# A change to a kernel

A Trainium2 kernel in raw Bass. Each change is traced through the code before it is run; then its result is given, and at the end why.

## The inputs

The reference program's inputs, by name, type and shape:

~~~text
x: float32 [512, 768]
src: int32 [8704]
dst: int32 [8704]
edge_type_3: int32 [8704]
edge_type_4: int32 [8704]
L0_gnn_W1: float32 [768, 6144]
L0_gnn_a_src1: float32 [8, 768]
L0_gnn_a_dst1: float32 [8, 768]
L0_gnn_b1: float32 [6144]
L0_gnn_W2: float32 [6144, 768]
L0_gnn_a_src2: float32 [1, 768]
L0_gnn_a_dst2: float32 [1, 768]
L0_gnn_b2: float32 [768]
L1_gnn_W1: float32 [3, 768, 768]
L1_gnn_q1: float32 [768, 4]
L1_gnn_k1: float32 [768, 4]
L1_gnn_b1: float32 [768]
L1_gnn_W2: float32 [3, 768, 768]
L1_gnn_q2: float32 [768, 1]
L1_gnn_k2: float32 [768, 1]
L1_gnn_b2: float32 [768]
L2_gnn_W1: float32 [4, 768, 768]
L2_gnn_root1: float32 [768, 768]
L2_gnn_b1: float32 [768]
L2_gnn_W2: float32 [4, 768, 768]
L2_gnn_root2: float32 [768, 768]
L2_gnn_b2: float32 [768]
L2_gnn_W3: float32 [4, 768, 768]
L2_gnn_root3: float32 [768, 768]
L2_gnn_b3: float32 [768]
L3_gnn_W1: float32 [768, 768]
L3_gnn_b1: float32 [768]
L3_gnn_W2: float32 [768, 768]
L3_gnn_b2: float32 [768]
~~~

## The kernel

This version passes the check below. Parts that the changes do not touch are left out, as marked.

~~~python
from contextlib import ExitStack
import concourse.bass as bass
import numpy as np
from concourse import mybir
F32 = mybir.dt.float32
F32R = mybir.dt.float32r
BF16 = mybir.dt.bfloat16
F16 = mybir.dt.float16
I16 = mybir.dt.int16
I32 = mybir.dt.int32
ALU = mybir.AluOpType
ACT = mybir.ActivationFunctionType
P = 128
N = 512
D = 768
E = 8704
NB = N // P
# ... lines 18 to 22 left out
REL4 = 4
# ... lines 24 to 33 left out
def early_loads(nc, ctx):
    early = ctx.enter_context(nc.sbuf_tensor("early", [P, NB * D + 8 * HW], F32))
# ... lines 36 to 44 left out
    ident = ctx.enter_context(nc.sbuf_tensor("ident", [P, P], F32))
    return {"early": (early, raw_in, res_in), "stores": (stored, last_stored), "counted": counted, "total_stored": total_stored, "ident": ident, "wkq": wkq, "kq_cols": kq_cols, "hidden_bias": hidden_bias}
def split_early(early):
    acc = early[:, 0:NB * D].rearrange("p (m f) -> p m f", m=NB)
    w_raw = early[:, NB * D:NB * D + 6 * HW].rearrange("p (t a f) -> p t a f", t=3, a=2)
    hv = early[:, NB * D + 6 * HW:NB * D + 8 * HW].rearrange("p (a f) -> p a f", a=2)
    return acc, w_raw, hv
# ... lines 52 to 71 left out
def count_and_weigh(nc, shared, x, weights, attn1, bias_rows, counts, masks, flag):
    edges, wkq, hidden_bias = shared["edges"], shared["wkq"], shared["hidden_bias"]
    with ExitStack() as ctx:
        def sb(name, shape, dt):
            return ctx.enter_context(nc.sbuf_tensor(name, shape, dt))
        def sem(name):
            return ctx.enter_context(nc.semaphore(name))
        early, raw_in, res_in = shared["early"]
        ident_f = shared["ident"]
# ... lines 81 to 84 left out
        with nc.sbuf_tensor("chunk_hot", [P, CH, CW], F16) as chunk_hot:
# ... lines 86 to 111 left out
        with nc.sbuf_tensor("slot_hot", [P, CH, P], F16) as slot_hot:
# ... lines 113 to 117 left out
        with nc.sbuf_tensor("fields_hot", [P, CH, 2, CW], F16) as fields_hot:
# ... lines 119 to 133 left out
        with nc.sbuf_tensor("past", [1, BUCKETS - 1, CW], F32) as past:
# ... lines 135 to 144 left out
        ps = ctx.enter_context(nc.psum_tensor("count_ps", [P, 8, N], F32))
# ... lines 146 to 197 left out
        def _(sp):
# ... lines 199 to 209 left out
            acc, w_raw, _ = split_early(early)
            sp.wait_ge(wt_turned, 6)
            sp.dma_start(acc, x).then_inc(res_in, 16)
# ... lines 213 to 515 left out
WEIGHT_BLOCKS = 2 * HEADS0 + 2 * REL3 + 3 * (REL4 + 1) + 2
# ... lines 517 to 540 left out
def graph_layers(nc, shared, x, weights, attn0, attn1, attn2, bias_cols, bias_rows, counts, masks, flag, kept, out):
# ... lines 542 to 544 left out
    with ExitStack() as ctx:
        def sb(name, shape, dt):
            return ctx.enter_context(nc.sbuf_tensor(name, shape, dt))
        def sem(name):
            return ctx.enter_context(nc.semaphore(name))
        with nc.sbuf_tensor("last_raw", [P, WT_PIECES, 2, HW], F32) as last_raw:
            pass
        cols_x = sb("cols_x", [P, 2, KB, N], F32R)
        with nc.sbuf_tensor("second_resid", [P, 2, KB * N], F32) as second_resid:
            pass
        wide = [sb("wide0", [P, 2, KB * N], F32R)]
        with nc.sbuf_tensor("first_resid", [P, 2, KB * N], F32) as first_resid:
            pass
        wide += [sb("wide1", [P, 2, KB * N], F32R)]
        with nc.sbuf_tensor("mask_rows", [P, REL3, NB, N], BF16) as mask_rows:
            pass
        wide += [sb("wide2", [P, 2, KB * N], F32R)]
        with nc.sbuf_tensor("fourth_parts", [P, 4, NB, N], I16) as fourth_parts:
# ... lines 563 to 570 left out
        acc, w_raw, hv = split_early(early)
# ... lines 572 to 579 left out
        ident = shared["ident"]
# ... lines 581 to 615 left out
        scale_bc = multi[:, 1024:].rearrange("p (r n) -> p r n", r=REL4)
        y_tiles = [yt[:, 0], yt[:, 1], multi[:, 2560:2560 + N]]
        acc_flat = acc.rearrange("p m f -> p (m f)")
# ... lines 619 to 637 left out
        ps = ctx.enter_context(nc.psum_tensor("ps", [P, 8, N], F32))
# ... lines 639 to 692 left out
        row_done = sem("row_done")
        row_read = sem("row_read")
# ... lines 695 to 717 left out
        acc_ready = sem("acc_ready")
# ... lines 719 to 722 left out
        cnt_in = sem("cnt_in")
# ... lines 724 to 741 left out
        def _(sp):
# ... lines 743 to 762 left out
            sp.dma_start(count16[0], counts[TOTAL]).then_inc(cnt_in, 16)
# ... lines 764 to 777 left out
            sp.dma_start(counts[REL4 - 1], parts4[:, 0]).then_inc(last_stored, 16)
# ... lines 779 to 790 left out
        def _(pool):
# ... lines 792 to 806 left out
            def probability_low(t):
                r, s = t // NB, t % NB
                pool.wait_ge(x_hi, 140 + t + 1)
                low_of(prob_sets[r % 2][:, 1, s, :], y_ring[t % 3], prob_sets[r % 2][:, 0, s, :]).then_inc(x_lo, 1)
            def relation_low(first_tile, first_pass, ahead=None):
                for r in range(REL3):
                    for u in range(8):
                        n, m = u // 4, u % 4
                        part = slice(n * HW, (n + 1) * HW)
                        if ahead is not None and (r, u) == (REL3 - 1, 7):
                            ahead()
                        pool.wait_ge(tile_copied, first_tile + 8 * r + u + 1)
                        low_of(rows[r][:, 1, m, part], hv[:, m % 2], rows[r][:, 0, m, part]).then_inc(rows_low, 1)
                        if m == 3 and first_pass + 2 * r + n not in (39, 44, 45):
                            weights_low(n, 3 * (first_pass + 2 * r + n))
            weights_low(1, 3)
            with pool.Fori(1, 17) as i:
                for slot in range(2):
                    weights_low(slot, i * 6 + 3 * slot)
            relation_low(64, 34)
            items = relational_items()
            for i, (h, s, c) in enumerate(items):
                if i < EARLY_TILES:
                    continue
                pool.wait_ge(x_hi, W_AT + i + 1)
                if i == EARLY_TILES or c is not None or items[i - 1][2] is not None:
                    pool.wait_ge(x_lo, W_AT + i)
                if c is None:
                    low_of(prob[:, 1, s % 4, :], y_ring1[i % 3], prob[:, 0, s % 4, :]).then_inc(x_lo, 1)
                    if (h, s) == (HEADS1 - 1, REL3 * NB - 1):
                        weights_low(1, 3 * 39)
                        pool.wait_ge(w_low, 3 * 40)
                else:
                    f, part = PIECES[2 * h + c]
                    low_of(cols_x[part, 1, f, :], y_ring1[i % 3][part], cols_x[part, 0, f, :]).then_inc(x_lo, 1)
            relation_low(88, 40, ahead=lambda: probability_low(0))
            for t in range(1, REL3 * NB):
                probability_low(t)
                if t == 2 * NB - 1:
                    weights_low(0, 3 * 44)
                    weights_low(1, 3 * 45)
            for i in range(8):
                m, part = i // 2, slice(i % 2 * HW, (i % 2 + 1) * HW)
                pool.wait_ge(acc_scaled, i + 1)
                nc.gpsimd.tensor_tensor(acc[:, m, part], acc[:, m, part], resid1[:, m, part], ALU.add).then_inc(resid_added, 1)
            with pool.Fori(23, PASSES // 2) as i:
                for slot in range(2):
                    weights_low(slot, i * 6 + 3 * slot)
        @block.tensor
        def _(pe):
            def product(j, m, left, free, value, turned=None, ready=None):
                if free is not None:
                    pe.wait_ge(free, value)
                for k in range(KB):
                    if turned is not None and m == 0:
                        pe.wait_ge(turn_lo, turned + k + 1)
                    if ready is not None:
                        pe.wait_ge(ready[0], ready[1] + k + 1)
                    if m == 0 and k % 2 == 0:
                        pe.wait_ge(w_low, j * 3 + (k // 2 + 1))
                    for a, b in ((0, 0), (0, 1), (1, 0)):
                        mm = nc.tensor.matmul(ps[:, m, 0:HW], left[:, a, k, m * P:(m + 1) * P], w_pair[:, slot_of[0], b, k, :],
                                              start=(k == 0 and a + b == 0), stop=(k == KB - 1 and a == 1))
                mm.then_inc(prod_done, 1)
            slot_of = [0]
            def turn_small(table, width):
                for m in range(NB):
                    mm = nc.tensor.transpose(ps[0:width, 6, m * P:(m + 1) * P], table[:, m, :], ident[:])
                mm.then_inc(misc_done, 1)
            def turn_source():
                for m in range(NB):
                    mm = nc.tensor.transpose(ps[0:2, 6, m * P:(m + 1) * P], kc[:, 0, m, :], ident[:])
                mm.then_inc(misc_done, 1)
            def spread_source():
                nc.tensor.matmul(ps[:, 7, :], ones[0:2, :], q_rows[0:2, :], start=True, stop=True).then_inc(misc_done, 1)
            def spread_uv():
# ... lines 883 to 896 stand in the diff
            turn(0, free=(last_read, middle_read))
            def turn_weights(g, base=0):
                if g >= 2:
                    pe.wait_ge(wt_copied, base + g - 1)
                for unit in range(2 * g, 2 * g + 2):
                    i, ft = unit // 3, unit % 3
                    if ft == 0 and base == 0:
                        pe.wait_ge(wt_in[i % 4], 16 * (i // 4 + 1))
                    raw = last_raw[:, i] if base else wt_raw[:, i % 4]
                    for a in range(2):
                        column = (unit % 2) * 2 * P + a * P
                        mm = nc.tensor.transpose(ps[:, 4 + g % 2, column:column + P], raw[:, a, ft * P:(ft + 1) * P], ident[:])
                mm.then_inc(wt_turned, 1)
            def weigh_weights(g, base=0):
                pe.wait_ge(wt_copied, base + g + 1)
                for unit in range(2 * g, 2 * g + 2):
                    i, ft = unit // 3, unit % 3
                    _, t, n = piece_at(i)
                    column = (t % 2) * 2 * P
                    end = n == 1 and ft == 2
                    mm = nc.tensor.matmul(ps[0:8, t // 2, column:column + 2 * P], kq_cols[:, 3 * n + ft, :],
                                          wt_cols[g % 2][:, (unit % 2) * 2 * P:(unit % 2 + 1) * 2 * P],
                                          start=(n == 0 and ft == 0), stop=end)
                    if end and t == 2:
                        mm.then_inc(wk_done, 1)
            def late_weights():
                for g in range(WT_GROUPS + 1):
                    if g == 1:
                        pe.wait_ge(rows_ready, 14)
                    if g < WT_GROUPS:
                        turn_weights(g)
                    if g >= 1:
                        weigh_weights(g - 1)
            def turn_late_weights():
                pe.wait_ge(rows_ready, 16)
                pe.wait_ge(wk_lo, 1)
                for k in range(KB):
                    for a in range(2):
                        column = 8 * (2 * k + a)
                        mm = nc.tensor.matmul(ps[:, 3, column:column + 8], wk_row[:, a, k * P:(k + 1) * P], sel[0:8, 0:8],
                                              start=True, stop=True)
                mm.then_inc(wk_turned, 1)
            def head(h, parity, j_rows, j_out, with_next, with_last):
                if with_next:
                    for u in range(8):
                        n, m = u // 4, u % 4
                        slot_of[0] = n
                        if n == 0:
                            if with_last:
                                pe.wait_ge(acc_added, h * 8 + (m - 3))
                            product(j_rows, m, cols_x, rows_ready, h * 8 + (4 + m + 1))
                        else:
                            product(j_rows + 1, m, cols_x, rows_ready, h * 8 + (8 + m + 1))
                        if u == (0 if with_last else 1):
                            pe.wait_ge(kc_ready, h + 1)
                            if with_last:
                                pe.wait_ge(rd_done, h)
                            turn_source()
                        elif u == (1 if with_last else 2):
                            if not with_last:
                                pe.wait_ge(flag_ready, 1)
                            pe.wait_ge(q_ready, h * 2 + 1)
                            if with_last:
                                pe.wait_ge(x_pre, h * 10)
                            spread_source()
                        elif u == 6:
                            pe.wait_ge(uv_ready, h + 1)
                            turn_small(uvc_of[0], 4)
                        elif u == 7:
                            pe.wait_ge(q_ready, h * 2 + 2)
                            spread_uv()
                if with_last:
                    out_product(h - 1, j_out, tile_copied if with_next else None, None if with_next else h)
                else:
                    late_weights()
                pe.wait_ge(x_lo, h * 10 + 4)
# ... lines 973 to 986 left out
            def out_product(x_head, j, before, small_of=None):
                if before is tile_copied:
                    pe.wait_ge(x_lo, x_head * 10 + 10)
                for u in range(8):
                    n, m = u // 4, u % 4
                    slot_of[0] = n
                    if n == 0 and before is tile_copied:
                        product(j, m, cols_y[0], rows_ready, x_head * 8 + (16 + 4 + m + 1))
                    else:
                        product(j + n, m, cols_y[0], acc_added, x_head * 8 + (4 + m + 1 if n == 0 else 8 + m + 1),
                                ready=(x_lo, x_head * 10 + 4) if u == 0 and before is not tile_copied else None)
                    if small_of is not None:
# ... lines 999 to 1032 left out
            nc.tensor.transpose(ps[0:1, 7, 0:P], most[:], ident[:]).then_inc(most_turned, 1)
# ... lines 1034 to 1067 left out
            weigh_last(6)
            turn_last(8)
            weigh_last(7)
            weigh_last(8)
            def turn_last_weights():
                pe.wait_ge(wk_hi, 2)
                for k in range(KB):
                    mm = nc.tensor.transpose(ps[:, 4, 8 * k:8 * (k + 1)], hv_rows[0:8, k * P:(k + 1) * P], ident[0:8, 0:8])
                mm.then_inc(wk_turned, 1)
            def row_sums(source, weights_of, x_base, first_sem, first_value, units, small=(), dotted=None, late=None):
                for s in range(NB):
                    pe.wait_ge(x_lo, x_base + s + 1)
                    for m in range(NB):
                        for a in range(2):
                            mm = nc.tensor.matmul(ps[:, 5, 2 * m:2 * m + 2], weights_of[:, a, s, m * P:(m + 1) * P], ones[:, 0:2],
                                                  start=(s + m + a == 0), stop=(s + a == NB), skip_group_check=True)
                    if s == NB - 1:
                        mm.then_inc(misc_done, 1)
                    for m in range(NB):
                        if s == 0:
                            pe.wait_ge(first_sem, first_value + m)
                            if dotted is not None:
                                pe.wait_ge(rows_ready, dotted + m)
                        for a, b in ((0, 0), (0, 1), (1, 0)):
                            mm = nc.tensor.matmul(ps[:, m, 0:HW], weights_of[:, a, s, m * P:(m + 1) * P], source[:, b, s, 0:HW],
                                                  start=(s + a + b == 0), stop=(s == NB - 1 and a == 1), skip_group_check=True)
                        if s == NB - 1:
                            mm.then_inc(row_done, 1)
                    if s in small:
                        small[s]()
                for m in range(NB):
                    pe.wait_ge(row_read, units + m + 1)
                    for s in range(NB):
                        for a, b in ((0, 0), (0, 1), (1, 0)):
                            mm = nc.tensor.matmul(ps[:, m, 0:HW], weights_of[:, a, s, m * P:(m + 1) * P],
                                                  source[:, b, s, HW:D],
                                                  start=(s + a + b == 0), stop=(s == NB - 1 and a == 1))
                    mm.then_inc(row_done, 1)
                    if m == 0 and late is not None:
                        late()
            def block_sums(source, weights_of, x_base, banks, side, before_tile, small=()):
                for i in range(side):
                    before_tile(i)
                for s in range(NB):
                    pe.wait_ge(x_lo, x_base + s + 1)
                    for m in range(NB):
                        for a in range(2):
                            mm = nc.tensor.matmul(ps[:, 5, 2 * m:2 * m + 2], weights_of[:, a, s, m * P:(m + 1) * P], ones[:, 0:2],
                                                  start=(s + m + a == 0), stop=(s + a == NB), skip_group_check=True)
                    if s == NB - 1:
                        mm.then_inc(misc_done, 1)
                    for i in range(side):
                        m, n = i // 2, i % 2
                        for a, b in ((0, 0), (0, 1), (1, 0)):
                            mm = nc.tensor.matmul(ps[:, banks[i], 0:HW], weights_of[:, a, s, m * P:(m + 1) * P],
                                                  source[:, b, s, n * HW:(n + 1) * HW],
                                                  start=(s + a + b == 0), stop=(s == NB - 1 and a == 1), skip_group_check=True)
                        if s == NB - 1:
                            mm.then_inc(row_done, 1)
                    if s in small:
                        small[s]()
                for i in range(side, 2 * NB):
                    m, n = i // 2, i % 2
                    before_tile(i)
                    for s in range(NB):
                        for a, b in ((0, 0), (0, 1), (1, 0)):
                            mm = nc.tensor.matmul(ps[:, banks[i], 0:HW], weights_of[:, a, s, m * P:(m + 1) * P],
                                                  source[:, b, s, n * HW:(n + 1) * HW],
                                                  start=(s + a + b == 0), stop=(s == NB - 1 and a == 1))
                    mm.then_inc(row_done, 1)
            def attention_tile(i):
                if i < 2:
                    pe.wait_ge(acc_added, 69 + FIRST_BANK[i])
                elif i == 4:
                    pe.wait_ge(wk_hi, 2)
                elif i >= 6:
# ... lines 1144 to 1149 stand in the diff
                    pe.wait_ge(kc_ready, kc_count)
                    turn_source()
                else:
                    pe.wait_ge(q_ready, q_count)
                    spread_source()
            def attention_rows():
                pe.wait_ge(wkq_ready, 4)
                for k in range(KB):
                    nc.tensor.matmul(ps[0:48, 6, :], wkq[:, k, :, :].rearrange("p a v -> p (a v)"), cols_x[:, 0, k, :],
                                     start=(k == 0), stop=(k == KB - 1), skip_group_check=True)
                    mm = nc.tensor.matmul(ps[0:24, 6, :], wkq[:, k, 0, :], cols_x[:, 1, k, :],
                                          start=False, stop=(k == KB - 1), skip_group_check=True)
                mm.then_inc(alpha_done, 1)
            def attention_columns():
                for m in range(NB):
                    mm = nc.tensor.matmul(ps[:, 5, 24 * m:24 * (m + 1)], alpha[0:112, m * P:(m + 1) * P], sel[0:112, :],
                                          start=True, stop=True)
                mm.then_inc(alpha_cols, 1)
            def spread_relation(i):
                r, h = i // HEADS1, i % HEADS1
                if i >= 2:
                    pe.wait_ge(max_done, 9 + i - 1)
                v = 8 * r + h
                nc.tensor.matmul(ps[:, (7, 4)[i % 2], :], sel[0:112, v:v + 1].to_broadcast([112, P]), alpha[0:112, :],
                                 start=True, stop=True).then_inc(spread_done, 1)
            def turn_all_uv():
                pe.wait_ge(uv_ready, 10)
                for m in range(NB):
                    mm = nc.tensor.transpose(ps[0:48, 6, m * P:(m + 1) * P], uvc[:, 48 * m:48 * (m + 1)], ident[:])
                mm.then_inc(misc_done, 24)
            def spread_one(g, w):
                v = 2 * g + w
                return nc.tensor.matmul(ps[:, 6 + g % 2, :], sel[0:48, v:v + 1].to_broadcast([48, P]), alpha[0:48, :],
                                        start=True, stop=True)
            def spread_v(g):
                if g >= 2:
                    pe.wait_ge(x_pre, tile_at((g - 2) // REL3, (g - 2) % REL3 * NB + NB - 1) + 1)
                spread_one(g, 1).then_inc(v_done, 1)
            def spread_u(g):
                pe.wait_ge(vb_ready, 10 + g)
                spread_one(g, 0).then_inc(u_done, 1)
            for r in range(REL3):
                for u in range(8):
                    n, m = u // 4, u % 4
                    slot_of[0] = n
                    if r == 0 and n == 0:
                        product(32, m, cols_x, row_read, 4 + m + 1, turned=KB)
                    else:
                        product(32 + 2 * r + n, m, cols_x, tile_copied, 64 + 8 * r + 4 * n - 4 + m + 1)
                    t = 8 * r + u
                    if t == 0:
                        attention_rows()
                    elif t == 1:
                        pe.wait_ge(alpha_lo, 1)
                        spread_relation(0)
                        attention_columns()
                        spread_relation(1)
                    elif t < REL3 * HEADS1:
                        spread_relation(t)
                    elif t == 16:
                        turn_all_uv()
                    elif t == 17:
                        pe.wait_ge(q_ready, 30)
                        spread_v(0)
                    elif t == 18:
                        spread_u(0)
                        spread_v(1)
                    elif t == 19:
                        spread_u(1)
            pe.wait_ge(tile_copied, 86)
            rounds = REL3 * HEADS1
            for g in range(rounds):
                h, r = g // REL3, g % REL3
                if r == 0 and h >= 2:
                    pe.wait_ge(agg_read, 48 + 2 * (h - 1))
                    pe.wait_ge(rd_done, 8 + h - 1)
                chunk0 = (0, 1, 3, 4)[h]
# ... lines 1227 to 1300 left out
            row_sums(rows[1], prob_sets[1], 144, row_read, 13, 16, {1: turn_last_uv, 2: spread_last_uv})
            pe.wait_ge(den_read, 3)
            pe.wait_ge(rows_low, 48)
            def third_tile(i):
                if 3 <= i < 7:
                    pe.wait_ge(row_read, 20 + LAST_BANK[i] + 1)
                elif i == 7:
                    pe.wait_ge(row_read, 24 + 1)
            block_sums(rows[2], prob, 148, LAST_BANK, LAST_SIDE, third_tile)
            def turn_back(ready, count):
                pe.wait_ge(ready, count + 1)
                for m in range(NB):
                    mm = nc.tensor.transpose(ps[:, SUM_BANK[count % KB], m * P:(m + 1) * P], cols[:, count % KB, m * P:(m + 1) * P], ident[:])
# ... lines 1314 to 1316 left out
            def edge_sums(number, cnt, back=None, scaled=cols_done, first_back=0):
                pe.wait_ge(cnt_lo, cnt)
                for f in range(KB):
                    t = number * KB + f
                    if t >= 2:
                        pe.wait_ge(y_done, t - 1)
                    if number < REL4 and f == 1:
                        pe.wait_ge(deg_read, number + 1)
                    if back is not None:
# ... lines 1326 to 1340 left out
            def source_sums(number, cnt, split, banks):
# ... lines 1342 to 1366 left out
            def layer_product(j, left, added, turned=None, ready=None):
                for u in range(8):
                    n, m = u // 4, u % 4
                    slot_of[0] = n
                    product(j + n, m, left, acc_added, added + 4 * n - 4 + m + 1, turned=turned if u == 0 else None,
                            ready=ready if u == 0 else None)
            def column_product(j, left, begin, end, turned=None, back=None, ready=None, meanwhile={}):
                for f in range(KB):
                    n, part = f // 3, slice(f % 3 * P, (f % 3 + 1) * P)
                    for k in range(KB):
                        if turned is not None and f == 0:
                            pe.wait_ge(turn_lo, turned + k + 1)
                        if ready is not None and f == 0:
                            pe.wait_ge(y_lo, ready + k + 1)
# ... lines 1381 to 1387 left out
                    if back is not None and f >= 1:
# ... lines 1389 to 1392 left out
            pe.wait_ge(row_read, 32)
            pe.wait_ge(den_read, 4)
            turn(KB * 2, ready=NB)
# ... lines 1396 to 1404 left out
            for layer in range(3):
                for r in range(REL4):
# ... lines 1407 to 1415 left out
                    if layer < 2:
                        more = {KB - 2: lambda: next_degrees(r)} if layer == 0 and r + 1 < REL4 else {}
# ... lines 1418 to 1425 left out
            pe.wait_ge(scale_ready, REL4)
            degrees(REL4, False)
# ... lines 1428 to 1433 left out
            column_product(74, cols_y[0], True, True, back=(cols_scaled, 0), ready=KB * 12)
            edge_sums(13, 13, KB * 2, cols_scaled, KB * 2)
            layer_product(76, cols_y[0], added, ready=(y_lo, KB * 13))
        @block.scalar
        def _(act):
# ... lines 1439 to 1446 left out
            def copy_tile(j, m, n, q, dst, first=False, lows=None, dots_done=None, direct=False):
                act.wait_ge(prod_done, j * 4 + (m + 1))
                if not first and not direct:
                    act.wait_ge(rows_ready, q - 1 if dots_done is None else dots_done)
                if lows is not None and lows > 1:
# ... lines 1452 to 1492 left out
            def head(h, parity, j_rows, j_out, with_next, with_last):
# ... lines 1494 to 1518 left out
                for s in range(NB + 1):
                    if not with_last:
                        copy_weights(4 + s, 5 + s)
                        if s == 0:
                            act.wait_ge(last_stored, 16 * REL4)
# ... lines 1524 to 1566 left out
            for m in range(NB):
                act.wait_ge(acc_added, 64 + NB + m + 1)
                copy(rows[0][:, 0, m, :], acc[:, m, :]).then_inc(rows_top, 1)
# ... lines 1570 to 1588 left out
            def keep(layer):
                act.wait_ge(acc_ready, NB * (layer + 1))
                act.dma_start(kept, acc).then_inc(kept_out, 16)
# ... lines 1592 to 1604 left out
            def exp_item(i):
                if i < len(items):
                    h, s, c = items[i]
                    if c is None:
# ... lines 1609 to 1612 left out
            def high_item(i):
                if i >= 1:
                    h, s, c = items[i - 1]
                    if c is None:
# ... lines 1617 to 1627 left out
            for r in range(REL3):
                for u in range(8):
                    n, m = u // 4, u % 4
                    t = 8 * r + u
                    if t == 7:
                        act.wait_ge(max_done, 13)
                        act.dma_start(mask[:], masks[3]).then_inc(mask_in, 16)
                        for i in range(REL3):
                            act.dma_start(count16[i], counts[SLOT3 + i]).then_inc(cnt_in, 16)
# ... lines 1637 to 1650 left out
            for i in range(5, len(items) + 1):
                result_tile = i < len(items) - 1 and items[i][2] is not None
# ... lines 1653 to 1661 left out
            act.dma_start(acc[:, 0:2], attn2.partition_broadcast(P)).then_inc(vec_in, 16)
# ... lines 1663 to 1701 left out
            act.dma_start(cnt16, counts[0]).then_inc(cnt_in, 16)
            def count_high(number):
                act.wait_ge(cnt_in, 16 * (4 + number))
                if number > 1:
                    act.wait_ge(edge_done, KB * (number - 1))
# ... lines 1707 to 1709 left out
            def load_count(number, matrix):
                act.wait_ge(cnt_lo, number)
                if number <= REL4:
                    act.wait_ge(deg_sum, 3 * number)
                act.dma_start(cnt16, matrix).then_inc(cnt_in, 16)
            act.wait_ge(fade_scaled, 1)
            for i in range(8):
                m, part = i // 2, slice(i % 2 * HW, (i % 2 + 1) * HW)
                nc.scalar.activation(acc[:, m, part], acc[:, m, part], ACT.Copy, scale=mx1[:, 1, 0, m:m + 1]).then_inc(acc_scaled, 1)
            def source_high(m):
                act.wait_ge(acc_ready, NB + m + 1)
                copy(rows[0][:, 0, m, :], acc[:, m, :]).then_inc(rows_high, 1)
# ... lines 1722 to 1730 left out
            def edge_high(number, dst):
                for f in range(KB):
                    t = number * KB + f
# ... lines 1734 to 1752 left out
            for layer in range(3):
# ... lines 1754 to 1757 left out
                for r in range(REL4):
                    edge_high(4 * layer + r, cols_y[r % 2])
                    if r + 1 < REL4:
                        count_high(4 * layer + r + 2)
                        load_count(4 * layer + r + 2, counts[TOTAL if layer == 2 and r == 2 else (r + 2) % REL4])
# ... lines 1763 to 1781 left out
            for m in range(NB):
                block_root(2, m)
                act.wait_ge(acc_ready, 2 * NB + m + 1)
                nc.scalar.activation(rows[0][:, 0, m, :], acc[:, m, :], ACT.Copy, scale=zc[:, 1, m:m + 1]).then_inc(rows_high, 1)
# ... lines 1786 to 1794 left out
            for m in range(NB):
                block_root(3, m)
                act.wait_ge(acc_ready, 3 * NB + m + 1)
                act.dma_start(out[:, m], acc[:, m, :]).then_inc(out_done, 16)
            act.wait_ge(out_done, 16 * NB)
        @block.vector
        def _(dve):
# ... lines 1802 to 1824 left out
            def split_tile(q, m, n, dst, dots, dotted=None, direct=False):
                dve.wait_ge(tile_copied, q + 1)
                if dotted is not None:
# ... lines 1828 to 1832 left out
                if dst is not None:
# ... lines 1834 to 1842 left out
            def source_columns(term, scaled=None, h=0):
                high, low_part = kc[:, h, :, 0], kc[:, h, :, 1]
                mark(nc.vector.tensor_copy(high.bitcast(F32R), term))
                if scaled is not None:
# ... lines 1847 to 1850 left out
            def maxima(misc, total, done, tiles=None, bank=7, spread=misc_done, mask=mask):
                if tiles is not None:
# ... lines 1853 to 1880 left out
            def weigh(w, slot, y, count, before=None):
                dve.wait_ge(x_exp, w + 1)
                if before is not None:
# ... lines 1884 to 1931 left out
            def product_tile(j, u, into_first=False):
# ... lines 1933 to 1935 left out
                if into_first:
                    copy(acc[:, m, part], ps[:, m, 0:HW]).then_inc(acc_added, 1)
                else:
                    add(acc[:, m, part], acc[:, m, part], ps[:, m, 0:HW]).then_inc(acc_added, 1)
# ... lines 1940 to 1961 left out
            def head(h, parity, j_rows, j_out, with_next, with_last):
# ... lines 1963 to 1984 left out
                if not with_last:
                    dve.wait_ge(wk_hi, 1)
                    sub(wk_row[:, 1, :], ps[0:8, 0:2, :].rearrange("p b n -> p (b n)")[:, 0:D], f32(wk_row[:, 0, :])).then_inc(wk_lo, 1)
                    nc.vector.memset(acc, 0.0).then_inc(acc_added, 8)
# ... lines 1989 to 2031 left out
            dve.wait_ge(cnt_in, 16)
# ... lines 2033 to 2045 left out
            for u in range(8):
                product_tile(30, u)
                if u >= NB:
# ... lines 2049 to 2051 left out
                    for v in range(2):
                        mark(dot((xt_row, yt_row)[v], acc[:, m, :], vec[:, v], 0.0, al[:, 0, v, m:m + 1]))
            wait_steps()
            source_columns(al[:, 0, 0], (ks[:, 0, 0], ks[:, 0, 1]))
            def rows_rest(m):
                dve.wait_ge(rows_top, m + 1)
                sub(rows[0][:, 1, m, :], acc[:, m, :], f32(rows[0][:, 0, m, :])).then_inc(rows_split, 1)
# ... lines 2059 to 2087 left out
            def count_low(number):
                dve.wait_ge(cnt_hi, number)
                sub(prob[:, 1], cnt16, f32(prob[:, 0])).then_inc(cnt_lo, 1)
            def count_sum(i):
                add(r_den[:], cnt16[:, 0, :], cnt16[:, 1, :]).then_inc(deg_sum, 1)
                for s in range(2, NB):
                    dve.wait_ge(deg_sum, 3 * i + s - 1)
                    add(r_den[:], r_den[:], cnt16[:, s, :]).then_inc(deg_sum, 1)
            def block_norm(layer, tile, after=None, order=None):
                def finish(m):
# ... lines 2098 to 2100 left out
                    nc.vector.tensor_scalar(acc[:, m, :], acc[:, m, :], stat[:, m, 0:1], sd[:, 1, m:m + 1],
                                            ALU.subtract, ALU.mult).then_inc(acc_ready, 1)
                for u in order or range(8):
# ... lines 2104 to 2107 left out
                    mark(nc.vector.bn_stats(bn[:, m, n], acc[:, m, n * HW:(n + 1) * HW]))
                    if n == 1:
# ... lines 2110 to 2113 left out
                        if after is not None and m >= 1:
                            after(m - 1)
                finish(NB - 1)
                if after is not None:
                    after(NB - 1)
            def attention_rows(u):
# ... lines 2120 to 2123 left out
                nc.vector.scalar_tensor_tensor(acc[:, m, part], ps[:, FIRST_BANK[i], 0:HW], zc[:, 1, m:m + 1], resid0[:, m, part],
                                               ALU.mult, ALU.add).then_inc(row_read, 1)
                dve.wait_ge(row_read, i + 1)
            def relation_rows(u):
# ... lines 2128 to 2132 left out
                nc.vector.scalar_tensor_tensor(acc[:, m, part], ps[:, LAST_BANK[i], 0:HW], zc[:, 1, m:m + 1], acc[:, m, part],
                                               ALU.mult, ALU.add).then_inc(row_read, 1)
                dve.wait_ge(row_read, 24 + i + 1)
# ... lines 2136 to 2143 left out
            dve.wait_ge(acc_ready, NB)
# ... lines 2145 to 2181 left out
            dve.wait_ge(cnt_in, 64)
# ... lines 2183 to 2186 left out
            def start(i):
                h, s, c = items[i]
                if c is None:
# ... lines 2190 to 2202 left out
            def middle(i):
                h, s, c = items[i]
                if c is None:
# ... lines 2206 to 2208 left out
            for i in range(len(items) + 1):
                result_tile = i < len(items) - 1 and items[i][2] is not None
# ... lines 2211 to 2219 left out
            def product_dots(r, u):
# ... lines 2221 to 2224 left out
                for v in range(2):
                    total = al1[:, v, r, 0, m:m + 1]
                    start = 0.0 if n == 0 else al_part[:, v, m:m + 1]
                    ins = dot(dot_scratch[v], ps[:, m, 0:HW], acc[:, v, part], start, al_part[:, v, m:m + 1] if n == 0 else total)
# ... lines 2229 to 2251 left out
            def read_rows(r, units):
                for u in units:
# ... lines 2254 to 2256 left out
                    if r == 0:
                        copy(acc[:, m, part], ps[:, m, 0:HW]).then_inc(row_read, 1)
                    else:
                        add(acc[:, m, part], acc[:, m, part], ps[:, m, 0:HW]).then_inc(row_read, 1)
# ... lines 2261 to 2269 left out
                    if r == 2 and u == 7:
                        probabilities(0, 2, 3)
                    if r and u == 4 - r:
                        dve.wait_ge(rows_ready, 64 + 8 * r + u + 1)
                        relation_logits(r - 1, 70 + 2 * (r - 1) + 1, 21 + r, 140)
                        if r == 2:
                            greatest(1)
                            mark(relation_parts(0, mx[:]))
                            relation_parts(1, mx[:]).then_inc(uv_ready, 1)
                dve.wait_ge(rows_ready, 72 + 8 * r)
                scale_sources(r, 1)
            source_columns(al1[:, 0, 2, 0])
            probabilities(0, 3)
            probabilities(1)
            read_denominators(79, True)
            read_rows(0, range(NB))
            dve.wait_ge(mask_in, 16 * 6)
            relation_logits(2, 80, 24, 148)
            read_rows(0, range(NB, 8))
            greatest(2)
            sub(mx1[:, 1, 0], mx1[:, 1, 0], mx[:]).then_inc(fade_in, 1)
            relation_parts(2, mx[:]).then_inc(uv_ready, 1)
            read_denominators(83, False)
            dve.wait_ge(row_read, 16)
            read_rows(1, range(NB))
            probabilities(2)
            add_bias_to_residual(1, resid1, b_row1)
            read_rows(1, range(NB, 8))
            dve.wait_ge(row_read, 24)
            dve.wait_ge(fade, 1)
            dve.wait_ge(den_read, 3)
            mark(nc.vector.tensor_tensor(zc[:, 0], zc[:, 0], mx1[:, 1, 0], ALU.mult))
            wait_steps()
            read_denominators(84, False)
            invert_denominators(4)
            nc.vector.tensor_tensor(mx1[:, 1, 0], mx1[:, 1, 0], zc[:, 1], ALU.mult).then_inc(fade_scaled, 1)
            block_norm(1, relation_rows, order=BLOCK_ORDER)
            turn(KB * 2)
            for m in range(NB):
                dve.wait_ge(rows_high, m + 1)
                sub(rows[0][:, 1, m, :], acc[:, m, :], f32(rows[0][:, 0, m, :])).then_inc(rows_split, 1)
            count_low(1)
            count_sum(0)
            def edge_tiles(number, scale, dst, banks=(4, 5) * 3):
                for f in range(KB + 1):
                    t = number * KB + f
                    if f < KB:
                        dve.wait_ge(edge_done, t + 1)
                        if t >= 2:
                            dve.wait_ge(y_lo, t - 1)
                        nc.vector.tensor_tensor(xt[:, f % 2], ps[:, banks[f], :], scale, ALU.mult).then_inc(y_done, 1)
                    if f >= 1:
                        dve.wait_ge(y_hi, t)
                        sub(dst[:, 1, f - 1, :], xt[:, (f - 1) % 2], f32(dst[:, 0, f - 1, :])).then_inc(y_lo, 1)
            def rows_back(count):
                f = count % KB
                dve.wait_ge(back_hi, count + 1)
                part = slice(f * P, (f + 1) * P)
                sub(rows[0][:, 1, :, part], ps[:, SUM_BANK[f], :].rearrange("p (m n) -> p m n", m=NB),
                    f32(rows[0][:, 0, :, part])).then_inc(back_lo, 1)
            def finish_columns(i, keep_columns):
                for f in range(KB + 1):
                    if f < KB:
                        dve.wait_ge(cols_done, KB * i + f + 1)
                        if keep_columns:
                            sub(cols_x[:, 1, f, :], cols[:, f, :], f32(cols_x[:, 0, f, :])).then_inc(turn_lo, 1)
                        else:
                            nc.vector.tensor_tensor(cols[:, f, :], cols[:, f, :], v_bc[:], ALU.mult).then_inc(cols_scaled, 1)
                    if f >= 1:
                        rows_back(KB * i + f - 1)
            added = 72
            for layer in range(3):
                for r in range(REL4):
                    number = 4 * layer + r
                    if layer == 0:
                        dve.wait_ge(misc_done, 84 + r + 1)
                        nc.vector.transpose(scale_bc[:, r], ps[:, 5, :]).then_inc(deg_read, 1)
# ... lines 2347 to 2357 stand in the diff
                            ins = add(cnt16[:, m, m * P:(m + 1) * P], cnt16[:, m, m * P:(m + 1) * P], ident[:])
                        ins.then_inc(diag_added, 1)
                        count_low(13)
                        dve.wait_ge(diag_added, 1)
                        count_sum(REL4)
                    if layer == 2:
                        for u in range(8):
                            if r:
                                dve.wait_ge(acc_added, added)
                            product_tile(64 + 2 * r, u, into_first=r == 0)
                        added += 8
                if layer < 2:
                    finish_columns(layer, True)
            dve.wait_ge(acc_added, added)
            dve.wait_ge(sd_ready, SD_BASE[2])
            mark(nc.vector.reciprocal(zc[:, 1], zc[:, 0]))
            nc.vector.reciprocal(v_bc[:], v_bc[:]).then_inc(scale_ready, 1)
            add_bias_to_residual(2)
            for m in range(NB):
                mark(add(acc[:, m, :], acc[:, m, :], resid[:, m, :]))
            wait_steps()
            def last_product(u):
                product_tile(72, u)
                dve.wait_ge(acc_added, added + u + 1)
            def scaled_rest(m):
                dve.wait_ge(rows_high, NB + m + 1)
                nc.vector.scalar_tensor_tensor(rows[0][:, 1, m, :], acc[:, m, :], zc[:, 1, m:m + 1], f32(rows[0][:, 0, m, :]),
                                               ALU.mult, ALU.subtract).then_inc(rows_split, 1)
            dve.wait_ge(scale_ready, 5)
            block_norm(2, last_product, scaled_rest)
            added += 8
            def gcn_tile(u, onto):
                n, m = u // 4, u % 4
                part = slice(n * HW, (n + 1) * HW)
                dve.wait_ge(prod_done, 76 * 4 + (u + 1))
                add(acc[:, m, part], ps[:, m, 0:HW], onto[:, m, part]).then_inc(acc_added, 1)
                dve.wait_ge(acc_added, added + u + 1)
            edge_tiles(12, v_bc[:], cols_y[0], GCN_BANK)
            finish_columns(2, False)
            edge_tiles(13, v_bc[:], cols_y[0])
            add_bias_to_residual(3)
            block_norm(3, lambda u: gcn_tile(u, resid))
def kernel(**inputs):
    import concourse.bacc as bacc
    from concourse.bass_utils import run_bass_kernel_spmd
    a = {name: np.ascontiguousarray(value) for name, value in inputs.items()}
    first0 = a["L0_gnn_W1"].reshape(D, HEADS0, D)
    second0 = a["L0_gnn_W2"].reshape(HEADS0, D, D)
    order = [first0[:, 0], first0[:, 1]]
    for h in range(HEADS0 - 2):
        order += [first0[:, h + 2], second0[h]]
    order += [second0[6], second0[7], *a["L1_gnn_W1"], *a["L1_gnn_W2"]]
    for i in "123":
        order += [a["L2_gnn_root" + i], *a["L2_gnn_W" + i]]
    order += [a["L3_gnn_W1"], a["L3_gnn_W2"]]
    weights = np.stack(order).reshape(WEIGHT_BLOCKS, 3, 2, P, 2, HW).transpose(0, 4, 1, 3, 2, 5)
    arrays = {
        "edges": np.stack([a["src"], a["dst"], a["edge_type_3"], a["edge_type_4"]]).reshape(4, P, CH).transpose(1, 0, 2),
        "x_rows": a["x"].reshape(NB, P, D).transpose(1, 0, 2),
        "weights": weights.reshape(2 * WEIGHT_BLOCKS, 3, P, 2 * HW),
        "attn0": np.stack([np.concatenate([a["L0_gnn_a_src1"], a["L0_gnn_a_src2"]]),
                           np.concatenate([a["L0_gnn_a_dst1"], a["L0_gnn_a_dst2"]])], 1),
        "attn1": np.stack([a["L1_gnn_k1"].T, a["L1_gnn_q1"].T]),
        "attn2": np.stack([a["L1_gnn_k2"].T, a["L1_gnn_q2"].T], 1),
        "bias_cols": np.concatenate([a["L0_gnn_b1"], a["L1_gnn_b1"]]).reshape(HEADS0 * KB + KB, P).T,
        "bias_rows": np.stack([a[n] for n in ("L0_gnn_b2", "L1_gnn_b2", "L2_gnn_b1", "L2_gnn_b2", "L2_gnn_b3",
                                              "L3_gnn_b1", "L3_gnn_b2")]),
    }
    arrays = {name: np.ascontiguousarray(value) for name, value in arrays.items()}
    nc = bacc.Bacc("TRN2", target_bir_lowering=False, num_devices=1)
    dram = {name: nc.dram_tensor(name, v.shape, mybir.dt.from_np(v.dtype), kind="ExternalInput").ap()
            for name, v in arrays.items()}
    out = nc.dram_tensor("out", [P, NB, D], F32, kind="ExternalOutput").ap()
    counts = nc.dram_tensor("counts", [8, P, NB, N], I16).ap()
    masks = nc.dram_tensor("masks", [4, P, NB, N], BF16).ap()
    flag = nc.dram_tensor("flag", [1, 1], I32).ap()
# ... lines 2434 to 2441 left out
~~~

## The check

Each version is built for the chip and then run in the instruction-level simulator with its race detector on. The run must end, and the outputs must be finite and agree with the reference within bounds. A version can fail by a data race, a semaphore race, a deadlock, NaN or inf, wrong values, a read of memory that it has not written, or a refusal by the build. The simulator fills memory that was never written with NaN and refuses most reads of bytes that still belong to an earlier tile.

## Change 1, to the kernel above

~~~diff
--- before.py
+++ after.py
@@ -883,14 +883,18 @@
                 nc.tensor.matmul(ps[:, 7, :], pick[:, 0:1].to_broadcast([4, P]), q_rows, start=True, stop=True)
                 nc.tensor.matmul(ps[:, 6, :], pick[:, 1:2].to_broadcast([4, P]), q_rows, start=True, stop=True).then_inc(misc_done, 1)
             def turn(count, ready=None, free=None):
+                if ready is not None:
+                    for m in range(NB - 1):
+                        pe.wait_ge(acc_ready, ready + m + 1)
+                        for f in range(4):
+                            nc.tensor.transpose(ps[:, 4 + f, m * P:(m + 1) * P], acc[:, m, f * P:(f + 1) * P], ident[:])
+                    pe.wait_ge(acc_ready, ready + NB)
                 for f in range(KB):
                     if free is not None and f < 4:
                         pe.wait_ge(free[f // 2], f % 2 + 1)
                     if f >= 4:
                         pe.wait_ge(turn_lo, count + f - 3)
-                    for m in range(NB):
-                        if f == 0 and ready is not None:
-                            pe.wait_ge(acc_ready, ready + m + 1)
+                    for m in range(NB - 1 if f < 4 and ready is not None else 0, NB):
                         mm = nc.tensor.transpose(ps[:, 4 + f % 4, m * P:(m + 1) * P], acc[:, m, f * P:(f + 1) * P], ident[:])
                     mm.then_inc(turn_done, 1)
             pe.wait_ge(res_in, 16)
@@ -1144,6 +1148,7 @@
                     pe.wait_ge(row_read, i - 6 + 1)
             pe.wait_ge(rows_split, NB)
             block_sums(rows[0], prob, 80, FIRST_BANK, FIRST_SIDE, attention_tile, {2: turn_last_weights})
+            pe.wait_ge(row_read, 4)
             turn(KB, ready=0)
             def max_round(kc_count, q_count, part):
                 if part == 0:
@@ -2347,11 +2352,12 @@
                         dve.wait_ge(deg_read, r + 1)
                         invert_columns(scale_bc[:, r], 1.0, ALU.max).then_inc(scale_ready, 1)
                         dve.wait_ge(scale_ready, r + 1)
+                        if r + 1 < REL4:
+                            dve.wait_ge(cnt_in, 16 * (4 + number + 2))
+                            count_sum(r + 1)
                     edge_tiles(number, scale_bc[:, r], cols_y[r % 2])
                     if number + 1 < 3 * REL4:
                         count_low(number + 2)
-                        if number + 1 < REL4:
-                            count_sum(number + 1)
                     else:
                         dve.wait_ge(cnt_in, 16 * 17)
                         for m in range(NB):
~~~

### Trace

1. Hunks in order.
 - Hunk 1, `turn` on the tensor queue: with `ready` given, blocks m = 0..2 for f = 0..3 go to PSUM banks 4..7 first, each m behind `acc_ready`. The f loop then does only m = 3 for f < 4. Touches banks 4..7, `acc`, `acc_ready`, `turn_done`.
 - Hunk 2: `pe.wait_ge(row_read, 4)` before `turn(KB, ready=0)`.
 - Hunk 3, vector queue: `count_sum(r + 1)` moves ahead of `edge_tiles`, behind a new `cnt_in` wait. Touches `r_den`, `cnt16`, `deg_sum`, `cnt_in`.

2. Coverage of `turn`. With `ready=None`, as in `turn(0, free=...)`, the range is `range(0, NB)` for every f, as before. With `ready`, f = 0..3 get m = 0,1,2 early and `range(3, 4)` later. f = 4,5 get `range(0, 4)`. All 24 blocks are transposed once, with the same columns. `mm` is always assigned in the second loop, so `turn_done` still rises 6 times. The Trainium skill says matmuls complete in program order, so an increment on m = 3 also covers m = 0..2 of that bank.

3. Could the interleaving over banks disturb results? Each transpose is a lone product with no accumulation, at columns m*128. A clear of `has_written` bits leaves data in place, as the skill's PSUM page states, so blocks already in the bank survive.

4. What order changes? Formerly bank 4 was touched from `acc_ready` = ready+1, and banks 5..7 only once `acc_ready` had reached ready+4. Now banks 5, 6 and 7 are touched from ready+1. Earlier readers of those three banks must be checked at both calls.

5. First call, `ready=0`. `block_sums(rows[0], prob, 80, FIRST_BANK, ...)` fills eight tiles, and `attention_rows` reads `ps[:, FIRST_BANK[i], 0:HW]` and increments `row_read`, then waits `i + 1`, so reads go in i order. `FIRST_BANK` is not printed, but waits constrain it. `product(32, m, cols_x, row_read, 4 + m + 1, ...)` overwrites bank m at `row_read` 5..8, consistent with tiles 4..7 in banks 0..3. `attention_tile` guards i = 6, 7 by `row_read` 1, 2, so tiles 0, 1 hold banks 2, 3, which agrees with `acc_added, 69 + FIRST_BANK[i]`, a wait on product banks. Tiles 2 and 3 are left for banks above 3.

6. Are tiles 2 and 3 read before the early transposes? `row_read` 4 is reached only after tiles 0..3 have been read, and the new wait precedes the whole `turn`. Without it `acc_ready` 1 would vouch for only the tiles read up to then. Later tiles sit in banks 0..3, outside 4..7. That explains the constant 4.

7. Bank 5 at the first call holds row sums `ps[:, 5, 2 * m:2 * m + 2]`. The scale `zc[:, 1, m:m + 1]` used by `attention_rows` comes from those sums, so `row_read` follows their reading. The reader's lines are left out. Bank 4, with `turn_last_weights`, is entered at `acc_ready` 1 as in the old code; its gate is not weakened and now has one wait more.

8. Could `row_read` 4 block? The vector queue reads tiles after `row_done`, all of which the tensor queue has issued by the end of `block_sums`. Tiles 6 and 7 needed only `row_read` 1 and 2. No cycle.

9. Second call, `turn(KB * 2, ready=NB)`. Just before it stand `pe.wait_ge(row_read, 32)` and `pe.wait_ge(den_read, 4)`. `relation_rows` ends on `24 + i + 1` = 32, so all eight last tiles are read whatever their bank, and bank 5's sums too. Early use of 5..7 is covered.

10. Reads of `acc`: m is transposed after `acc_ready` ready+m+1, incremented by `finish(m)`. In `block_norm` the later blocks m+1.. are other bytes. Closed.

11. Reuse by f = 4, 5: banks 4 and 5 wait `turn_lo` count+1, count+2, unchanged.

12. Hunk 3 counts. Old: `count_sum(number + 1)` for number 0..2. New: r + 1 < 4 in layer 0, r = 0..2. Same three calls, `deg_sum` +3 each, and the inner waits `3 * i + s - 1` keep their meaning.

13. Does `cnt16` hold the right matrix? `count_high(k)` waits `cnt_in, 16 * (4 + k)` for matrix k, so k = number+2 gives 16*(number+6). The new wait has the same value: 96, 112, 128. The next transfer sits in `load_count(number + 2, ...)`, which waits `cnt_lo` number+2 and `deg_sum` 3*(number+2). Both come after this sum, so there is no overwrite and only one transfer in flight.

14. Could the new wait deadlock? At r = 0 it needs `load_count(1, ...)`; its line is left out, but the printed loop body starts at `load_count(2)` and `count_high(2)` needs its data, so it stands earlier than the r loop, behind `cnt_lo` 1 and `deg_sum` 3, both raised by `count_low(1)` and `count_sum(0)`. At r = 1 it needs `load_count(2)`, which follows `edge_high(0)`, `cnt_lo` 2 and `deg_sum` 6. All are produced in trip r = 0. Trip r = 2 needs `load_count(3)` likewise. No cycle.

15. Is `r_den` still being read? The degree product for r raises `misc_done` to 84+r+1, and the vector queue waits for it before the transpose in this trip, so the overwrite follows the read.

16. Does `deg_sum` arriving early let `degrees(r+1)` hit bank 5 while `edge_tiles(r)` reads it? Formerly `deg_sum` implied all six edge tiles were read. Now it does not. `next_degrees(r)` runs in `meanwhile` at f = KB-2 of the column product, behind its own wait for `y_done`, and `y_done` follows the PSUM read by `xt`. The exact call is left out. `edge_sums(r+1)` at f = 1 still waits `deg_read`.

17. Scratch aliasing of `r_den` with tiles live in `edge_tiles` cannot be seen; no printed line shows one.

18. Weighing. The riskiest new access is the early transpose into banks 6 and 7 at the first call, closed by `pe.wait_ge(row_read, 4)`; next is bank 5 against the early sum, closed by `y_done`. No fault is found, so a pass is forecast, with the unseen layout and call lines as the remaining doubt.

Verdict before the run: it passes the check (chance of passing: 80 in 100).

### Result

The version passed the check.

## Why change 1 passed

A near version failed with a data race:

~~~text
PsumBankConflict: PSUM bank conflict (core 0): PE WRITE(ps) and the earlier DVE READ(ps) both use PSUM bank 7, partitions 0-31, and nothing orders them: the earlier instruction is DVE instruction #1169 and engine PE is only synchronized with DVE instructions through #1168.
[cut]
~~~

From that version to this one:

~~~diff
--- before.py
+++ after.py
@@ -1149,4 +1149,5 @@
             pe.wait_ge(rows_split, NB)
             block_sums(rows[0], prob, 80, FIRST_BANK, FIRST_SIDE, attention_tile, {2: turn_last_weights})
+            pe.wait_ge(row_read, 4)
             turn(KB, ready=0)
             def max_round(kc_count, q_count, part):
~~~

The change lets the transposes reach banks 5, 6 and 7 as soon as `pe.wait_ge(acc_ready, ready + m + 1)` passes for m = 0. Before it, only bank 4 was written that early; the banks above had `acc_ready` at ready+4 behind them.

At the first call, tiles of `block_sums` still lie there. The printed waits place them: tiles 6 and 7 reuse the banks of tiles 0 and 1, and `product(32, m, cols_x, row_read, 4 + m + 1, turned=KB)` frees banks 0 to 3 at `row_read` 5 to 8. So tiles 4 to 7 are in banks 0 to 3 and tiles 0 and 1 in banks 2 and 3; tiles 2 and 3 most likely hold banks 6 and 7. `pe.wait_ge(row_read, 4)` covers both, since each `attention_rows` waits `i + 1` before the next.

Without that line the run reports a PE write and a DVE read in bank 7 with nothing ordering them: DVE #1169, with PE synchronized only through #1168. The read is likely tile 3's `scalar_tensor_tensor`, later than the `finish(0)` that raised `acc_ready` to 1.

The rule is in the message and in the Trainium skill's PSUM page: two engines on one bank and quadrant need an ordering, and a collision is an error on trn2. The near version on a chip: not run. At the second call `pe.wait_ge(row_read, 32)` already covers every tile.

The trace in hindsight. The forecast was right, and for the right cause. Steps 5 and 6 decided it: they placed tiles 2 and 3 above bank 3 and tied the constant 4 to their reads; the near run's bank 7 agrees. Recounted, `cnt_in` 96, 112, 128 and the last `row_read` 32 hold. Steps 7, 14, 15 and 16 rested partly on left-out lines: the reader of the row sums, `load_count(1)`, the degree product that reads `r_den`, and the call of `column_product`. The pass settles those doubts, and the scratch doubt of step 17, for the checker only; on a chip they are not run.

To carry over. When PSUM writes are moved ahead of waits they used to follow, list every bank now written earlier, find the last reader of each, and check that a wait that covers that reader precedes the first write.
